# A change to a kernel

A Trainium2 kernel in Tile for eight cores. Each change is traced through the code before it is run; then its result is given, and at the end why.

## The reference

~~~python
import numpy as np
import jax
import jax.numpy as jnp
def _softmax(x, axis=-1):
    return jax.nn.softmax(x, axis=axis)
def _gelu(x):
    return jax.nn.gelu(x, approximate=True)
def _silu(x):
    return jax.nn.silu(x)
def _sigmoid(x):
    return jax.nn.sigmoid(x)
def _layernorm(x, axis=-1, eps=1e-05):
    m = jnp.mean(x, axis=axis, keepdims=True)
    v = jnp.var(x, axis=axis, keepdims=True)
    return (x - m) / jnp.sqrt(v + eps)
def _scatter_add(tgt, idx, src, axis=0):
    return tgt.at[idx].add(src)
def _segment_sum(src, seg, n):
    return jax.ops.segment_sum(src, seg, n)
kernel_name = 'mk_seq_postln_d1_jaxref_r8_5b0756'
def setup_float32(seed: int=0):
    np.random.seed(seed)
    _w = jnp.asarray
    def _L0_attn_setup():
        import jax, jax.numpy as jnp
        import numpy as np
        import math
        D_MODEL, D_C, D_R, NH = (128, 128, 32, 16)
        HD = D_MODEL // NH
        B, T = (2, 256)
        def _rope_tables(T, d_R):
            inv_freq = 1.0 / 10000.0 ** (jnp.arange(0, d_R, 2, dtype=jnp.float32) / d_R)
            t = jnp.arange(T, dtype=jnp.float32)
            freqs = jnp.outer(t, inv_freq)
            return (jnp.cos(freqs), jnp.sin(freqs))
        def _rotary_apply(x, cos, sin):
            d = x.shape[-1]
            x1, x2 = (x[..., :d // 2], x[..., d // 2:])
            return jnp.concatenate([x1 * cos - x2 * sin, x2 * cos + x1 * sin], axis=-1)
        key = jax.random.key(0)
        ks = jax.random.split(key, 8)
        s = lambda fan_in: 1.0 / math.sqrt(fan_in)
        return {'x': jax.random.normal(ks[0], (B, T, D_MODEL), jnp.float32), 'W_kv_down': jax.random.normal(ks[1], (D_MODEL, D_C), jnp.float32) * s(D_MODEL), 'W_k_up': jax.random.normal(ks[2], (D_C, D_MODEL), jnp.float32) * s(D_C), 'W_v_up': jax.random.normal(ks[3], (D_C, D_MODEL), jnp.float32) * s(D_C), 'W_q': jax.random.normal(ks[4], (D_MODEL, D_MODEL), jnp.float32) * s(D_MODEL), 'W_q_rope': jax.random.normal(ks[5], (D_MODEL, D_R), jnp.float32) * s(D_MODEL), 'W_k_rope': jax.random.normal(ks[6], (D_C, D_R), jnp.float32) * s(D_C), 'W_o': jax.random.normal(ks[7], (D_MODEL, D_MODEL), jnp.float32) * s(D_MODEL)}
    _L0_attn_in = _L0_attn_setup()
    def _L0_ffn_setup():
        import jax, jax.numpy as jnp
        import numpy as np
        TOP_K = 2
        def _gelu(x):
            return jax.nn.gelu(x, approximate=False)
        key = jax.random.key(0)
        ks = jax.random.split(key, 6)
        B, S, D, F, E = (2, 256, 128, 256, 8)
        sc_g = 1.0 / np.sqrt(D)
        def xav(k, shape, fan_in, fan_out):
            lim = np.sqrt(6.0 / (fan_in + fan_out))
            return jax.random.uniform(k, shape, jnp.float32, -lim, lim)
        return {'x': jax.random.normal(ks[0], (B, S, D), jnp.float32), 'Wg': xav(ks[1], (D, E), D, E), 'Wu': xav(ks[2], (E, D, F), D, F), 'Wd': xav(ks[3], (E, F, D), F, D), 'W1': xav(ks[4], (D, F), D, F), 'W2': xav(ks[5], (F, D), F, D)}
    _L0_ffn_in = _L0_ffn_setup()
    _d = {'L0_attn_x': _L0_attn_in['x'], 'L0_attn_W_kv_down': _L0_attn_in['W_kv_down'], 'L0_attn_W_k_up': _L0_attn_in['W_k_up'], 'L0_attn_W_v_up': _L0_attn_in['W_v_up'], 'L0_attn_W_q': _L0_attn_in['W_q'], 'L0_attn_W_q_rope': _L0_attn_in['W_q_rope'], 'L0_attn_W_k_rope': _L0_attn_in['W_k_rope'], 'L0_attn_W_o': _L0_attn_in['W_o'], 'L0_ffn_Wg': _L0_ffn_in['Wg'], 'L0_ffn_Wu': _L0_ffn_in['Wu'], 'L0_ffn_Wd': _L0_ffn_in['Wd'], 'L0_ffn_W1': _L0_ffn_in['W1'], 'L0_ffn_W2': _L0_ffn_in['W2']}
    _x0 = _d['L0_attn_x']
    _d['L0_attn_x'] = jax.random.normal(jax.random.fold_in(jax.random.key(0), 1), (32, 256, 128), dtype=_x0.dtype)
    del _x0
    return _d
def reference_float32(L0_attn_x, L0_attn_W_kv_down, L0_attn_W_k_up, L0_attn_W_v_up, L0_attn_W_q, L0_attn_W_q_rope, L0_attn_W_k_rope, L0_attn_W_o, L0_ffn_Wg, L0_ffn_Wu, L0_ffn_Wd, L0_ffn_W1, L0_ffn_W2):
    def _L0_attn_ref(x, W_kv_down, W_k_up, W_v_up, W_q, W_q_rope, W_k_rope, W_o):
        import jax, jax.numpy as jnp
        import numpy as np
        import math
        D_MODEL, D_C, D_R, NH = (128, 128, 32, 16)
        HD = D_MODEL // NH
        B, T = (2, 256)
        def _rope_tables(T, d_R):
            inv_freq = 1.0 / 10000.0 ** (jnp.arange(0, d_R, 2, dtype=jnp.float32) / d_R)
            t = jnp.arange(T, dtype=jnp.float32)
            freqs = jnp.outer(t, inv_freq)
            return (jnp.cos(freqs), jnp.sin(freqs))
        def _rotary_apply(x, cos, sin):
            d = x.shape[-1]
            x1, x2 = (x[..., :d // 2], x[..., d // 2:])
            return jnp.concatenate([x1 * cos - x2 * sin, x2 * cos + x1 * sin], axis=-1)
        Bb, Tt, _ = x.shape
        cos, sin = _rope_tables(Tt, D_R)
        cos = cos[None]
        sin = sin[None]
        c_kv = x @ W_kv_down
        k_rope = _rotary_apply(c_kv @ W_k_rope, cos, sin)
        k = (c_kv @ W_k_up).reshape(Bb, Tt, NH, HD)
        v = (c_kv @ W_v_up).reshape(Bb, Tt, NH, HD)
        q = (x @ W_q).reshape(Bb, Tt, NH, HD)
        q_rope = _rotary_apply(x @ W_q_rope, cos, sin)
        scale = math.sqrt(HD + D_R)
        scores = jnp.einsum('bqhd,bkhd->bhqk', q, k)
        scores = scores + jnp.einsum('bqr,bkr->bqk', q_rope, k_rope)[:, None]
        scores = scores / scale
        causal = jnp.triu(jnp.ones((Tt, Tt), dtype=bool), k=1)
        scores = jnp.where(causal[None, None], -jnp.inf, scores)
        w = jax.nn.softmax(scores, axis=-1)
        attn = jnp.einsum('bhqk,bkhd->bqhd', w, v).reshape(Bb, Tt, D_MODEL)
        return attn @ W_o
    def _L0_ffn_ref(x, Wg, Wu, Wd, W1, W2):
        import jax, jax.numpy as jnp
        import numpy as np
        TOP_K = 2
        def _gelu(x):
            return jax.nn.gelu(x, approximate=False)
        B, S, D = x.shape
        E = Wu.shape[0]
        T = B * S
        xt = x.reshape(T, D)
        probs = jax.nn.softmax(xt @ Wg, axis=-1)
        topv, topi = jax.lax.top_k(probs, TOP_K)
        topv = topv / jnp.sum(topv, axis=-1, keepdims=True)
        cw = jnp.zeros((T, E), x.dtype).at[jnp.arange(T)[:, None], topi].set(topv)
        h = _gelu(jnp.einsum('td,edf->tef', xt, Wu))
        y = jnp.einsum('tef,efd->ted', h, Wd)
        moe = jnp.einsum('ted,te->td', y, cw)
        shared = _gelu(xt @ W1) @ W2
        return (shared + moe).reshape(B, S, D)
    x = L0_attn_x
    x = _layernorm(x + _L0_attn_ref(x, L0_attn_W_kv_down, L0_attn_W_k_up, L0_attn_W_v_up, L0_attn_W_q, L0_attn_W_q_rope, L0_attn_W_k_rope, L0_attn_W_o), axis=-1)
    x = _layernorm(x + _L0_ffn_ref(x, L0_ffn_Wg, L0_ffn_Wu, L0_ffn_Wd, L0_ffn_W1, L0_ffn_W2), axis=-1)
    return x
_drawn_inputs = setup_float32
def setup_float32(seed=0):
    import zlib
    import numpy as np
    out = dict(_drawn_inputs(seed))
    spreads = {}
    factors = {}
    for name, (base, spread) in spreads.items():
        noise = np.random.default_rng([zlib.crc32(name.encode()), seed]).standard_normal(out[name].shape)
        drawn = base * np.exp(spread * noise) if base else spread * noise
        out[name] = jnp.asarray(drawn.astype(out[name].dtype))
    for name, factor in factors.items():
        out[name] = (out[name] * factor).astype(out[name].dtype)
    return out
def setup_inputs():
    return {k: jnp.asarray(v).astype(jnp.bfloat16) for k, v in setup_float32(0).items()}
def reference(**inputs):
    out = reference_float32(**{k: v.astype(jnp.float32) for k, v in inputs.items()})
    return jax.tree.map(lambda v: v.astype(jnp.bfloat16), out)
~~~

## The kernel

This version passes the check below.

~~~python
import math
from contextlib import ExitStack
import ml_dtypes
import numpy as np
import concourse.bass as bass
from concourse import mybir
AF = mybir.ActivationFunctionType
ALU = mybir.AluOpType
AX = mybir.AxisListType
BF = mybir.dt.bfloat16
F32 = mybir.dt.float32
I32 = mybir.dt.int32
ET = mybir.EngineType
PSUM = bass.MemoryType.PSUM
NB = 4
T = 256
D = 128
NH = 16
HD = 8
DR = 32
SCALE = 1.0 / math.sqrt(HD + DR)
EPS = 1e-5
def input_shard_spec():
    return {"L0_attn_x": (("core_a", "core_b", "hbm"), None, None)}
def _consts():
    inv = 1.0 / 10000.0 ** (np.arange(0, DR, 2, dtype=np.float32) / DR)
    fr = np.outer(np.arange(T, dtype=np.float32), inv).astype(np.float32)
    cos, sin = np.cos(fr).T, np.sin(fr).T
    tab = np.concatenate([cos, cos, -sin, sin] * 2, axis=0).astype(np.float32)
    p = np.arange(128)
    maskc = np.stack([((p % 64 >= 32) | ((p % 64) // 8 == j)) for j in range(4)], 1).astype(np.float32)
    f32 = np.concatenate([tab, maskc], axis=1)
    sel = np.zeros((128, 2, 128), np.float32)
    for r in range(2):
        for m in range(32):
            for h in range(2):
                sel[64 * h + m, h, 64 * r + 32 + m] = sel[64 * h + 32 + m, h, 64 * r + 32 + m] = 1
    sel = sel.reshape(128, 256)
    return f32, sel.astype(ml_dtypes.bfloat16)
def kernel(tc, ins, outs):
    nc = tc.nc
    out = outs[0]
    x = ins["L0_attn_x"]
    V, A, PE, G, SP = nc.vector, nc.scalar, nc.tensor, nc.gpsimd, nc.sync
    cf_np, sel_np = _consts()
    cf_d = nc.inline_tensor(cf_np, name="cf32")
    sel_d = nc.inline_tensor(sel_np, name="selbf")
    dsc = nc.dram_tensor("cwscratch", [NB, 16, 128], BF)
    with ExitStack() as es:
        sb = es.enter_context(tc.tile_pool(name="sb", bufs=1))
        wk = es.enter_context(tc.tile_pool(name="wk", bufs=2))
        pS = es.enter_context(tc.tile_pool(name="pS", bufs=2, space=PSUM))
        pO = es.enter_context(tc.tile_pool(name="pO", bufs=2, space=PSUM))
        pM = es.enter_context(tc.tile_pool(name="pM", bufs=2, space=PSUM))
        ev = sb.tile([128, NB, 8, 2 * D], BF, name="ev")
        with tc.manual_schedule(), ExitStack() as cs:
            _body(nc, tc, ins, out, x, V, A, PE, G, SP, cf_d, sel_d, dsc, sb, wk, pS, pO, pM, ev, cs)
def _body(nc, tc, ins, out, x, V, A, PE, G, SP, cf_d, sel_d, dsc, sb, wk, pS, pO, pM, ev, cs):
    def mtile(name):
        return pM.tile([128, 512], F32, name=name, tag="m")
    def mbf(name):
        return pM.tile([128, 1024], BF, name=name, tag="m")
    kD = nc.dram_tensor("fbk", [NB, 128, 2, T], BF)
    qD = nc.dram_tensor("fbq", [NB, 128, 2, 4, T], BF)
    vD = nc.dram_tensor("fbv", [NB, NH, T, HD], BF)
    xn = sb.tile([128, NB, 2, D], BF, name="xn")
    xs = sb.tile([128, NB, 2, D], BF, name="xs")
    xv = x.rearrange("b (p s) d -> p b s d", s=2)
    xnv = x.rearrange("b (s p) d -> p b s d", s=2)
    idt = sb.tile([128, 128], BF, name="idt")
    sel = sb.tile([128, 256], BF, name="sel")
    avg = sb.tile([128, 128], BF, name="avg")
    cf = sb.tile([128, 260], F32, name="cf")
    wkd = sb.tile([128, 128], BF, name="wkd")
    wkr = sb.tile([128, 160], BF, name="wkr")
    wvu = sb.tile([128, 128], BF, name="wvu")
    wq = sb.tile([128, 128], BF, name="wq")
    wqr = sb.tile([128, 32], BF, name="wqr")
    wo = sb.tile([128, 128], BF, name="wo")
    wgb = sb.tile([128, 8], BF, name="wgb")
    wu = sb.tile([128, 9, 256], BF, name="wu")
    wd = sb.tile([128, 9, 2, 128], BF, name="wd")
    wqE = sb.tile([128, 2, 2, 64], BF, name="wqE")
    wkE = sb.tile([128, 2, 2, 64], BF, name="wkE")
    wt = sb.tile([128, 128], BF, name="wt")
    wv = sb.tile([128, 128], BF, name="wv")
    epsb = sb.tile([128, 1], F32, name="epsb")
    vaug = sb.tile([128, 8, NH, 9], BF, name="vaug")
    pwm = sb.tile([128, 2], F32, name="pwm")
    pwn = sb.tile([128, 1], F32, name="pwn")
    pwe = sb.tile([128, 16], F32, name="pwe")
    warm = sb.tile([128, 512], BF, name="warm")
    xT = sb.tile([128, NB, T], BF, name="xT")
    kT = sb.tile([128, NB, 2, T], BF, name="kT")
    qm = sb.tile([128, NB, 2, 4, T], BF, name="qm")
    at = sb.tile([128, NB, 2, NH, HD], BF, name="at")
    aT = sb.tile([128, NB, T], BF, name="aT")
    z = sb.tile([128, NB, 2, D], BF, name="z")
    zT = sb.tile([128, NB, T], BF, name="zT")
    cwb = sb.tile([128, NB, 8, 2, 128], BF, name="cwb")
    cwa = sb.tile([128, NB, 8, 2], BF, name="cwa")
    wg4 = sb.tile([128, 4, 8], BF, name="wg4")
    tr = sb.tile([128, NB, T], BF, name="tr")
    rcp = sb.tile([128, NB, 2, NH], F32, name="rcp")
    badi = sb.tile([1, NB], I32, name="badi")
    onec = sb.tile([128, 1], BF, name="onec")
    yo = sb.tile([128, NB, 2, D], BF, name="yo")
    tab, maskc = cf[:, 0:256], cf[:, 256:260]
    idb = idt[:]
    SP.dma_start(out=xn[:, 0], in_=xnv[:, 0])
    A.dma_start(out=wkr[:, 0:128], in_=ins["L0_attn_W_k_up"][:, :])
    G.memset(idt[:], 0.0)
    G.affine_select(idt[:], idt[:], pattern=[[-1, 128]], compare_op=ALU.not_equal, fill=1.0, base=0, channel_multiplier=1)
    V.memset(warm[:], 0.0)
    V.memset(wqE[:], 0.0)
    V.memset(wkE[:], 0.0)
    SP.dma_start(out=wkd[:], in_=ins["L0_attn_W_kv_down"][:, :])
    A.dma_start(out=wkr[:, 128:160], in_=ins["L0_attn_W_k_rope"][:, :])
    G.dma_start(out=wvu[:], in_=ins["L0_attn_W_v_up"][:, :])
    SP.dma_start(out=wq[:], in_=ins["L0_attn_W_q"][:, :])
    A.dma_start(out=wqr[:], in_=ins["L0_attn_W_q_rope"][:, :])
    G.dma_start(out=sel[:], in_=sel_d[:, :])
    SP.dma_start(out=cf[:], in_=cf_d[:, :])
    A.preload_act_table_set("natural_log_exp_and_others")
    SP.dma_start_transpose(out=xT[:, 1:4].rearrange("d b t -> d (b t)"), in_=x[1:4].rearrange("b t d -> (b t) d"))
    SP.dma_start(out=wo[:], in_=ins["L0_attn_W_o"][:, :])
    SP.dma_start(out=wgb[:], in_=ins["L0_ffn_Wg"][:, :])
    SP.dma_start(out=xs[:], in_=xv)
    for b in range(NB):
        G.memset(vaug[:, 2 * b : 2 * b + 2, :, 8:9], 1.0)
    G.memset(onec[:], 1.0)
    G.memset(avg[:], 1.0 / 128)
    G.memset(pwm[:], -0.5)
    G.memset(pwn[:], -1.0)
    G.memset(pwe[:], math.e)
    V.memset(epsb[:], EPS)
    def dummy(n, k=512):
        dmy = mtile("dmy")
        for _ in range(n):
            PE.matmul(dmy[:, 0:k], warm[:, 0:128], warm[:, 0:k], start=True, stop=True)
    dummy(6)
    def xpose(b):
        px = mbf("px")
        for s in range(2):
            PE.transpose(px[:, s * 128 : s * 128 + 128], xn[:, b, s, :], idb)
        V.tensor_copy(xT[:, b, :], px[:, 0:256])
    def gate_setup():
        pt = mbf("pt")
        PE.transpose(pt[:, 0:128], wo[:], idb)
        woT = sb.tile([128, 128], BF, name="woT")
        V.tensor_copy(woT[:], pt[:, 0:128])
        pg = mtile("pg")
        PE.matmul(pg[:, 0:8], avg[:], wgb[:], start=True, stop=True)
        wgc = sb.tile([128, 8], F32, name="wgc")
        V.tensor_tensor(wgc[:], wgb[:], pg[:, 0:8], op=ALU.subtract)
        V.tensor_copy(wg4[:, 0], wgc[:])
        V.tensor_tensor(wg4[:, 1], wgc[:], wg4[:, 0], op=ALU.subtract)
        return woT
    def gate_setup2(woT):
        pw = mtile("pw")
        PE.matmul(pw[:, 0:8], woT[:], wg4[:, 0], start=True, stop=False)
        PE.matmul(pw[:, 0:8], woT[:], wg4[:, 1], start=False, stop=True)
        V.tensor_copy(wg4[:, 2], pw[:, 0:8])
        V.tensor_tensor(wg4[:, 3], pw[:, 0:8], wg4[:, 2], op=ALU.subtract)
    def proj_t(b):
        ptt = mtile("ptt")
        PE.matmul(ptt[:, 0:256], wt[:], xT[:, b, :], start=True, stop=True)
        V.tensor_tensor(tr[:, b], ptt[:, 0:256], tab, op=ALU.mult)
    qts = {}
    def proj_q(b, g):
        pq = mtile("pq")
        if g == 0:
            qts[b] = wk.tile([128, 2, T], BF, name="qT")
        PE.matmul(pq[:, 0:256], wqE[:, g].rearrange("p r c -> p (r c)"), xT[:, b, :], start=True, stop=False)
        PE.matmul(pq[:, 0:256], sel[:, 0:128], tr[:, b], start=False, stop=True)
        V.tensor_copy(qts[b][:, g], pq[:, 0:256])
    def proj_k(b, g):
        pk = mtile("pk")
        PE.matmul(pk[:, 0:256], wkE[:, g].rearrange("p r c -> p (r c)"), xT[:, b, :], start=True, stop=False)
        PE.matmul(pk[:, 0:256], sel[:, 128:256], tr[:, b], start=False, stop=True)
        V.tensor_copy(kT[:, b, g], pk[:, 0:256])
    def qmask(b, js=(0, 1, 2, 3)):
        for j in js:
            V.tensor_scalar(qm[:, b, :, j, :], qts[b][:], maskc[:, j : j + 1], None, op0=ALU.mult)
    def proj_v(b):
        pv = mtile("pv")
        for qt in range(2):
            PE.matmul(pv[:, qt * 128 : qt * 128 + 128], xT[:, b, qt * 128 : qt * 128 + 128], wv[:], start=True, stop=True)
        E = V.tensor_copy if b == 0 else A.copy
        E(vaug[:, 2 * b : 2 * b + 2, :, 0:8], pv[:, 0:256].rearrange("p (n h d) -> p n h d", n=2, h=NH))
    STEPS = [(b, g, kt, jp) for b in range(NB) for g in range(2) for (kt, jp) in ((0, 0), (0, 1), (1, 0))]
    prs = {}
    pos = {0: pO.tile([128, 512], F32, name="po", tag="o")}
    started = set()
    def scores(i):
        b, g, kt, jp = STEPS[i]
        s = pS.tile([128, 2, 512], F32, name="s")
        for r in range(2):
            rs = slice(64 * r, 64 * r + 64)
            rhs = qm[rs, b, g, 2 * jp : 2 * jp + 2, :] if kt == 0 else qm[rs, b, g, :, 128:256]
            PE.matmul(s[:, r, :], kT[rs, b, g, kt * 128 : kt * 128 + 128], rhs, start=True, stop=True, tile_position=(64 * r, 0))
        pr = wk.tile([128, 2, 512], BF, name="pr", bufs=6)
        A.activation(pr[:], s[:], AF.Exp, scale=SCALE)
        if kt == 0:
            dv = pr[:].rearrange("p r (j q) -> p (r j) q", q=256)[:, :, 0:128]
        else:
            dv = pr[:].rearrange("p r (j q) -> p (r j) q", q=128)
        n = 4 if kt == 0 else 8
        G.affine_select(dv, dv, pattern=[[0, n], [1, 128]], compare_op=ALU.is_ge, fill=0.0, base=0, channel_multiplier=-1)
        prs[i] = pr
    def pv_mm(i):
        b, g, kt, jp = STEPS[i]
        pr = prs.pop(i)
        first = i % 6 == 0
        if first:
            started.add(b)
        if first and b > 0:
            pos[b] = pO.tile([128, 512], F32, name="po", tag="o")
        po = pos[b][:, 0:288].rearrange("p (a h c) -> p a h c", a=2, h=NH)
        for r in range(2):
            for jj in range(2 if kt == 0 else 4):
                h = 8 * g + 4 * r + (2 * jp + jj if kt == 0 else jj)
                if kt == 0:
                    for qt in (1, 0):
                        c = jj * 256 + qt * 128
                        PE.matmul(po[:, qt, h, :], pr[:, r, c : c + 128], vaug[:, 2 * b, h, :], start=first, stop=(qt == 0), skip_group_check=True)
                        first = False
                else:
                    PE.matmul(po[:, 1, h, :], pr[:, r, jj * 128 : jj * 128 + 128], vaug[:, 2 * b + 1, h, :], start=False, stop=True, skip_group_check=True)
        if i % 6 == 5:
            rc = rcp[:, b].unsqueeze(3)
            V.reciprocal(rc, po[:, :, :, 8:9])
            V.tensor_tensor(at[:, b], po[:, :, :, 0:8], rc.to_broadcast([128, 2, NH, HD]), op=ALU.mult)
    cks = {}
    def check_a(b, n):
        rv = rcp[:, b : b + n].rearrange("p b a h -> p (b a h)")
        g1 = wk.tile([128, 32 * n], F32, name=f"g1_{n}")
        g2 = wk.tile([128, 32 * n], BF, name=f"g2_{n}")
        V.tensor_scalar(g1[:], rv, 1e-18, None, op0=ALU.is_gt)
        V.scalar_tensor_tensor(g2[:], rv, 1e18, g1[:], op0=ALU.is_lt, op1=ALU.mult)
        cks[b] = g2
    def check_b(b, n):
        pb = mtile("pb")
        PE.matmul(pb[0:1, 0 : 32 * n], onec[:], cks[b][:], start=True, stop=True)
        gs = wk.tile([1, 1], F32, name="gs")
        V.tensor_reduce(gs[:], pb[0:1, 0 : 32 * n], axis=AX.X, op=ALU.min)
        V.tensor_scalar(badi[:, b : b + 1], gs[:], 127.5, None, op0=ALU.is_gt)
    def guard(b, n):
        bad = nc.values_load(badi[:, b : b + 1], engines=[ET.Pool], min_val=0, max_val=1)
        with tc.If(bad != 0, preferred_fallthrough_block=False):
            for bb in range(b, b + n):
                exact_attention(bb)
    def exact_attention(b):
        def ft(shape, name, dt=F32):
            return wk.tile(shape, dt, name=name, bufs=1)
        G.dma_start(out=kD[b], in_=kT[:, b])
        G.dma_start(out=qD[b], in_=qm[:, b])
        for a in range(2):
            G.dma_start(out=vD[b][:, a * 128 : a * 128 + 128, :].rearrange("h p d -> p h d"), in_=vaug[:, 2 * b + a, :, 0:8])
        kr = ft([128, DR, T], "x_kr", BF)
        G.dma_start(out=kr[:], in_=kD[b, 32:64, 0, :].unsqueeze(0).to_broadcast([128, DR, T]))
        qr = ft([128, 2, DR], "x_qr", BF)
        q8 = ft([128, 2, NH, HD], "x_q8", BF)
        for a in range(2):
            G.dma_start(out=qr[:, a, :], in_=qD[b, 32:64, 0, 0, a * 128 : a * 128 + 128].rearrange("m p -> p m"))
            for h in range(NH):
                g, r, j = h // 8, (h // 4) % 2, h % 4
                row = 64 * r + 8 * j
                G.dma_start(out=q8[:, a, h, :], in_=qD[b, row : row + 8, g, j, a * 128 : a * 128 + 128].rearrange("m p -> p m"))
        tmp = ft([128, HD, T], "x_tmp")
        srope = ft([128, 2, T], "x_srope")
        def dot(dst, k, q):
            G.tensor_tensor(tmp[:], k, q.unsqueeze(2).to_broadcast([128, HD, T]), op=ALU.mult)
            for st in (4, 2, 1):
                G.tensor_tensor(tmp[:, 0:st], tmp[:, 0:st], tmp[:, st : 2 * st], op=ALU.add)
            G.tensor_tensor(dst, dst, tmp[:, 0], op=ALU.add)
        for a in range(2):
            G.memset(srope[:, a], 0.0)
            for c in range(0, DR, HD):
                dot(srope[:, a], kr[:, c : c + HD], qr[:, a, c : c + HD])
        k8 = ft([128, HD, T], "x_k8", BF)
        v8 = ft([128, T, HD], "x_v8", BF)
        sc = ft([128, 8, T], "x_sc")
        m = ft([128, 8, T], "x_m")
        d0 = ft([128, 8, T // 2], "x_d0")
        d1 = ft([128, 8, T // 2], "x_d1")
        def tree_sum(t, st):
            while st:
                G.tensor_tensor(t[:, :, 0:st], t[:, :, 0:st], t[:, :, st : 2 * st], op=ALU.add)
                st //= 2
        for g in range(2):
            for a in range(2):
                for hh in range(8):
                    row = 64 * (hh // 4) + 8 * (hh % 4)
                    G.dma_start(out=k8[:], in_=kD[b, row : row + 8, g, :].unsqueeze(0).to_broadcast([128, HD, T]))
                    G.tensor_copy(sc[:, hh], srope[:, a])
                    dot(sc[:, hh], k8[:], q8[:, a, 8 * g + hh, :])
                G.affine_select(sc[:], sc[:], pattern=[[0, 8], [-1, T]], compare_op=ALU.is_ge, fill=-3e38, base=128 * a, channel_multiplier=1)
                G.tensor_copy(m[:], sc[:])
                st = T // 2
                while st:
                    lo, hi, p, n = m[:, :, 0:st], m[:, :, st : 2 * st], d0[:, :, 0:st], d1[:, :, 0:st]
                    G.tensor_tensor(p, hi, lo, op=ALU.subtract)
                    G.tensor_scalar(p, p, 0.0, None, op0=ALU.is_gt)
                    G.tensor_scalar(n, p, -1.0, 1.0, op0=ALU.mult, op1=ALU.add)
                    G.tensor_tensor(hi, hi, p, op=ALU.mult)
                    G.tensor_tensor(lo, lo, n, op=ALU.mult)
                    G.tensor_tensor(lo, lo, hi, op=ALU.add)
                    st //= 2
                G.tensor_tensor(sc[:], sc[:], m[:, :, 0:1].to_broadcast([128, 8, T]), op=ALU.subtract)
                G.tensor_scalar(sc[:], sc[:], SCALE, None, op0=ALU.mult)
                G.tensor_tensor(sc[:], pwe[:, 0:1].unsqueeze(2).to_broadcast([128, 8, T]), sc[:], op=ALU.pow)
                G.tensor_copy(m[:], sc[:])
                tree_sum(m, T // 2)
                G.tensor_tensor(m[:, :, 0:1], m[:, :, 0:1], pwn[:].unsqueeze(2).to_broadcast([128, 8, 1]), op=ALU.pow)
                G.tensor_tensor(sc[:], sc[:], m[:, :, 0:1].to_broadcast([128, 8, T]), op=ALU.mult)
                for hh in range(8):
                    h = 8 * g + hh
                    G.dma_start(out=v8[:], in_=vD[b, h].unsqueeze(0).to_broadcast([128, T, HD]))
                    G.tensor_tensor(tmp[:], v8[:].rearrange("p k d -> p d k"), sc[:, hh].unsqueeze(1).to_broadcast([128, HD, T]), op=ALU.mult)
                    tree_sum(tmp, T // 2)
                    G.tensor_copy(at[:, b, a, h, :], tmp[:, :, 0])
    def fin1(b):
        pa = mbf("pa")
        for qt in range(2):
            PE.transpose(pa[:, qt * 128 : qt * 128 + 128], at[:, b, qt].rearrange("p h d -> p (h d)"), idb)
        if b < 2:
            V.tensor_copy(aT[:, b], pa[:, 0:256])
        else:
            A.copy(aT[:, b], pa[:, 0:256])
    fst = {}
    nds = {}
    def fin2a(b):
        pw = mtile("pw")
        av = aT[:, b].rearrange("h (p s) -> h s p", s=2)
        xTv = xT[:, b].rearrange("h (p s) -> h s p", s=2)
        for s in range(2):
            PE.matmul(pw[:, s * 128 : s * 128 + 128], av[:, s, :], wo[:], start=True, stop=True)
        for s in range(2):
            lg = pw[:, 256 + s * 8 : 264 + s * 8]
            PE.matmul(lg, xTv[:, s, :], wg4[:, 0], start=True, stop=False)
            PE.matmul(lg, xTv[:, s, :], wg4[:, 1], start=False, stop=False)
            PE.matmul(lg, av[:, s, :], wg4[:, 2], start=False, stop=False)
            PE.matmul(lg, av[:, s, :], wg4[:, 3], start=False, stop=True)
        lg = pw[:, 256:272].rearrange("p (s e) -> p s e", s=2)
        u = wk.tile([128, 2, D], F32, name="u")
        V.tensor_tensor(u[:], pw[:, 0:256].rearrange("p (s d) -> p s d", s=2), xs[:, b], op=ALU.add)
        st = wk.tile([128, 2, 6], F32, name="st")
        mv = wk.tile([128, 2, 2], F32, name="mv")
        for s in range(2):
            V.bn_stats(st[:, s], u[:, s])
        mx = wk.tile([128, 2, 8], F32, name="mx")
        for s in range(2):
            V.max(mx[:, s], lg[:, s])
        for s in range(2):
            V.bn_aggr(mv[:, s], st[:, s])
        dl = wk.tile([128, 2, 8], F32, name="dl")
        mk = wk.tile([128, 2, 8], F32, name="mk")
        if b < 1:
            V.tensor_tensor(dl[:], lg, mx[:, :, 0:1].to_broadcast([128, 2, 8]), op=ALU.subtract)
        else:
            V.tensor_tensor(dl[:], lg, mx[:, :, 0:1].to_broadcast([128, 2, 8]), op=ALU.is_ge)
            nd = wk.tile([128, 2, 1], F32, name="nd")
            V.tensor_tensor(nd[:], mx[:, :, 0:1], mx[:, :, 1:2], op=ALU.subtract)
            nds[b] = nd
        V.tensor_tensor(mk[:], lg, mx[:, :, 1:2].to_broadcast([128, 2, 8]), op=ALU.is_ge)
        fst[b] = [u, mv, dl, mk]
    def fin2b(b):
        u, mv, dl, mk = fst[b]
        rs = wk.tile([128, 2, 1], F32, name="rs")
        if b < 2:
            A.activation(rs[:], mv[:, :, 1:2], AF.Ln, bias=epsb[:])
            A.activation(rs[:], rs[:], AF.Exp, scale=-0.5)
        else:
            V.tensor_scalar(rs[:], mv[:, :, 1:2], EPS, None, op0=ALU.add)
            G.tensor_tensor(rs[:], rs[:], pwm[:].unsqueeze(2), op=ALU.pow)
        fst[b].append(rs)
    def fin2c(b):
        u, mv, dl, mk, rs = fst[b]
        if b < 1:
            V.tensor_tensor(dl[:], dl[:], rs[:].to_broadcast([128, 2, 8]), op=ALU.mult)
        else:
            V.tensor_tensor(nds[b][:], nds[b][:], rs[:], op=ALU.mult)
        for s in range(2):
            V.tensor_scalar(z[:, b, s], u[:, s], mv[:, s, 0:1], rs[:, s, 0:1], op0=ALU.subtract, op1=ALU.mult)
        ex = wk.tile([128, 2, 8], F32, name="ex")
        fst[b].append(ex)
    def fin2d(b):
        u, mv, dl, mk, rs, ex = fst[b]
        if b < 1:
            A.activation(ex[:], dl[:], AF.Exp)
        else:
            nd = nds[b]
            w2 = wk.tile([128, 2, 1], F32, name="w2")
            A.activation(nd[:], nd[:], AF.Tanh, scale=0.5)
            V.tensor_tensor(ex[:], dl[:], nd[:].to_broadcast([128, 2, 8]), op=ALU.mult)
            V.tensor_scalar(w2[:], nd[:], -0.5, 0.5, op0=ALU.mult, op1=ALU.add)
            for s in range(2):
                V.scalar_tensor_tensor(cwa[:, b, :, s], mk[:, s], w2[:, s], ex[:, s], op0=ALU.mult, op1=ALU.add)
            return
        V.tensor_tensor(ex[:], ex[:], mk[:], op=ALU.mult)
        sm = wk.tile([128, 2], F32, name="sm")
        V.reduce_sum(sm[:], ex[:], axis=AX.X)
        V.reciprocal(sm[:], sm[:])
        V.tensor_tensor(cwa[:, b].rearrange("p e s -> p s e"), ex[:], sm[:].unsqueeze(2).to_broadcast([128, 2, 8]), op=ALU.mult)
    def fin3(b):
        pz = mbf("pz")
        for s in range(2):
            PE.transpose(pz[:, s * 128 : s * 128 + 128], z[:, b, s], idb)
        if b < 2:
            V.tensor_copy(zT[:, b], pz[:, 0:256])
        else:
            A.copy(zT[:, b], pz[:, 0:256])
    def fin4(b):
        pc = mbf("pc")
        PE.transpose(pc[0:16, 0:128], cwa[:, b].rearrange("p e s -> p (e s)"), idb)
        cwT = wk.tile([16, 128], BF, name="cwT")
        V.tensor_copy(cwT[:], pc[0:16, 0:128])
        SP.dma_start(out=dsc[b], in_=cwT[:])
        SP.dma_start(out=cwb[:, b].rearrange("q e s p -> q (e s p)"), in_=dsc[b].flatten().unsqueeze(0).to_broadcast([128, 2048]))
    UNITS = [("ex", 0, e) for e in (0, 2, 4)] + [("sh", 0, 0), ("ex", 0, 6)] + [("ex", 1, e) for e in (0, 2, 4, 6)]
    UNITS += [("ex", 2, 0), ("ex", 2, 2), ("ex", 2, 4), ("ex", 2, 6), ("sh", 1, 0)]
    UNITS += [("hf", s, e) for s in range(2) for e in (0, 4)]
    POOL_UNITS = (4, 6)
    hts = {}
    pys = {}
    def up(i):
        kind, a, e = UNITS[i]
        pu = pS.tile([128, 2, 512], F32, name="s")
        h = wk.tile([128, 2, 512], BF, name="h", bufs=6)
        if kind == "sh":
            for ft in range(2):
                PE.matmul(pu[:, ft, :], wu[:, 8, ft * 128 : ft * 128 + 128], zT[:, 2 * a : 2 * a + 2, :], start=True, stop=True)
        elif kind == "ex":
            for k in range(2):
                for ft in range(2):
                    PE.matmul(pu[:, k, ft * 256 : ft * 256 + 256], wu[:, e + k, ft * 128 : ft * 128 + 128], zT[:, a, :], start=True, stop=True)
        else:
            for k in range(4):
                for ft in range(2):
                    c = (k % 2) * 256 + ft * 128
                    PE.matmul(pu[:, k // 2, c : c + 128], wu[:, e + k, ft * 128 : ft * 128 + 128], zT[:, 3, a * 128 : a * 128 + 128], start=True, stop=True)
        A.activation(h[:], pu[:], AF.Gelu)
        hts[i] = h
    def scale(i):
        kind, a, e = UNITS[i]
        h = hts[i]
        if kind == "sh":
            return
        h2 = wk.tile([128, 2, 512], BF, name="h2", bufs=6)
        if kind == "ex":
            E = G if i in POOL_UNITS else V
            E.tensor_tensor(
                h2[:].rearrange("f k (a t) -> f k a t", a=2),
                h[:].rearrange("f k (a t) -> f k a t", a=2),
                cwb[:, a, e : e + 2].rearrange("f k s p -> f k (s p)").unsqueeze(2).to_broadcast([128, 2, 2, 256]),
                op=ALU.mult,
            )
        else:
            V.tensor_tensor(
                h2[:].rearrange("f k2 (k a t) -> f (k2 k) a t", a=2, k=2),
                h[:].rearrange("f k2 (k a t) -> f (k2 k) a t", a=2, k=2),
                cwb[:, 3, e : e + 4, a, :].unsqueeze(2).to_broadcast([128, 4, 2, 128]),
                op=ALU.mult,
            )
        hts[i] = h2
    def get_py(b):
        if b in pys:
            return False
        pys[b] = pO.tile([128, 512], F32, name="po", tag="o")
        return True
    def down(i):
        kind, a, e = UNITS[i]
        h = hts.pop(i)
        if kind == "sh":
            for b in (2 * a, 2 * a + 1):
                first = get_py(b)
                for ft in range(2):
                    for s in range(2):
                        c = (b % 2) * 256 + s * 128
                        PE.matmul(pys[b][:, s * 128 : s * 128 + 128], h[:, ft, c : c + 128], wd[:, 8, ft, :], start=first, stop=False, skip_group_check=True)
                        first = False
        elif kind == "ex":
            first = get_py(a)
            for k in range(2):
                for ft in range(2):
                    for s in range(2):
                        c = ft * 256 + s * 128
                        PE.matmul(pys[a][:, s * 128 : s * 128 + 128], h[:, k, c : c + 128], wd[:, e + k, ft, :], start=first, stop=(e + k == 7 and ft == 1), skip_group_check=True)
                        first = False
        else:
            for k in range(4):
                for ft in range(2):
                    c = (k % 2) * 256 + ft * 128
                    PE.matmul(pys[3][:, a * 128 : a * 128 + 128], h[:, k // 2, c : c + 128], wd[:, e + k, ft, :], start=False, stop=(e + k == 7 and ft == 1), skip_group_check=True)
    fns = {}
    ccx = []
    def finish_a(b, ss, act):
        n = len(ss)
        s0 = ss[0]
        u2 = wk.tile([128, n, D], F32, name=f"u2_{n}")
        st = wk.tile([128, n, 6], F32, name=f"st_{n}")
        mv = wk.tile([128, n, 2], F32, name=f"mv_{n}")
        V.tensor_tensor(u2[:], pys[b][:, s0 * 128 : (s0 + n) * 128].rearrange("p (s d) -> p s d", s=n), z[:, b, s0 : s0 + n], op=ALU.add)
        for s in range(n):
            V.bn_stats(st[:, s], u2[:, s])
        for s in range(n):
            V.bn_aggr(mv[:, s], st[:, s])
        rs = wk.tile([128, n, 1], F32, name=f"rs_{n}")
        if act:
            A.activation(rs[:], mv[:, :, 1:2], AF.Ln, bias=epsb[:])
            A.activation(rs[:], rs[:], AF.Exp, scale=-0.5)
        else:
            V.tensor_scalar(rs[:], mv[:, :, 1:2], EPS, None, op0=ALU.add)
            G.tensor_tensor(rs[:], rs[:], pwm[:, 0:n].unsqueeze(2), op=ALU.pow)
        fns[b, s0] = (u2, mv, rs)
    def finish_b(b, ss, sem):
        n = len(ss)
        s0 = ss[0]
        u2, mv, rs = fns[b, s0]
        E = G if b < 2 else V
        for s in range(n):
            E.tensor_scalar(yo[:, b, s0 + s], u2[:, s], mv[:, s, 0:1], rs[:, s, 0:1], op0=ALU.subtract, op1=ALU.mult)
        if n == 2:
            evv = ev[:, b]
        else:
            evv = ev[:, b].rearrange("p r c -> p (r c)")[:, s0 * 1024 : s0 * 1024 + 1024].rearrange("p (r c) -> p r c", r=8)
        inc = ccx[0].remote_dma_broadcast_einops(
            evv, yo[:, b, s0 : s0 + n].rearrange("p s d -> p (s d)"), remote_sem=ccx[0].sems[sem], repeat="R p c -> S p R c"
        )
        ov = out.rearrange("(r b) (p s) d -> p b r s d", b=NB, s=2)[:, b, :, s0 : s0 + n, :]
        def store(split):
            ccx[0].wait_inc(ccx[0].sems[sem], inc, acquire=[evv])
            src = evv.rearrange("p r (s d) -> p r s d", s=n)
            if split:
                SP.dma_start(out=ov[:, 0:4], in_=src[:, 0:4])
                A.dma_start(out=ov[:, 4:8], in_=src[:, 4:8])
            else:
                SP.dma_start(out=ov, in_=src)
        return store
    def keep_warm(n, k=224):
        for _ in range(n):
            b = max(pos)
            PE.matmul(pos[b][:, 288 : 288 + k], warm[:, 0:128], warm[:, 0:k], start=b not in started, stop=True, skip_group_check=True)
    xpose(0)
    ptk = mbf("ptk")
    PE.transpose(ptk[:, 0:128], wkd[:], idb)
    wkdT = sb.tile([128, 128], BF, name="wkdT")
    V.tensor_copy(wkdT[:], ptk[:, 0:128])
    dummy(7, 128)
    V.tensor_copy(wt[:, 0:32], wqr[:])
    V.tensor_copy(wt[:, 32:48], wqr[:, 16:32])
    V.tensor_copy(wt[:, 48:64], wqr[:, 0:16])
    pf = mtile("pf")
    PE.matmul(pf[:, 0:160], wkdT[:], wkr[:], start=True, stop=True)
    V.tensor_copy(wt[:, 64:96], pf[:, 128:160])
    V.tensor_copy(wt[:, 96:112], pf[:, 144:160])
    V.tensor_copy(wt[:, 112:128], pf[:, 128:144])
    A.copy(wkE[:, :, :, 0:32], pf[:, 0:128].rearrange("p (g r c) -> p g r c", g=2, r=2))
    V.tensor_copy(wqE[:, :, :, 0:32], wq[:].rearrange("p (g r c) -> p g r c", g=2, r=2))
    dummy(5, 128)
    proj_t(0)
    pk = pS.tile([128, 2, 512], F32, name="s")
    pq0 = pM.tile([128, 512], F32, name="pq0", tag="m")
    pq1 = pM.tile([128, 512], F32, name="pq1", tag="m")
    pqs = (pq0, pq1)
    for g in range(2):
        PE.matmul(pk[:, g, 0:256], wkE[:, g].rearrange("p r c -> p (r c)"), xT[:, 0, :], start=True, stop=False)
        PE.matmul(pqs[g][:, 0:256], wqE[:, g].rearrange("p r c -> p (r c)"), xT[:, 0, :], start=True, stop=False)
    for g in range(2):
        PE.matmul(pk[:, g, 0:256], sel[:, 128:256], tr[:, 0], start=False, stop=True)
        PE.matmul(pqs[g][:, 0:256], sel[:, 0:128], tr[:, 0], start=False, stop=True)
    A.copy(kT[:, 0, 0, :], pk[:, 0, 0:256])
    for j in range(4):
        V.tensor_scalar(qm[:, 0, 0, j, :], pq0[:, 0:256], maskc[:, j : j + 1], None, op0=ALU.mult)
    A.copy(kT[:, 0, 1, :], pk[:, 1, 0:256])
    keep_warm(5)
    scores(0)
    pfv = pO.tile([128, 512], F32, name="po", tag="o")
    PE.matmul(pfv[:, 0:128], wkdT[:], wvu[:], start=True, stop=True)
    keep_warm(4)
    scores(1)
    V.tensor_copy(wv[:], pfv[:, 0:128])
    qt0 = wk.tile([128, T], BF, name="qt0")
    V.tensor_copy(qt0[:], pq1[:, 0:256])
    for j in range(4):
        V.tensor_scalar(qm[:, 0, 1, j, :], qt0[:], maskc[:, j : j + 1], None, op0=ALU.mult)
    SP.dma_start(out=wu[:, 8, :], in_=ins["L0_ffn_W1"][:, :])
    SP.dma_start(out=wd[:, 8], in_=ins["L0_ffn_W2"].rearrange("(a f) d -> f a d", f=128))
    SP.dma_start(out=wu[:, 0:8, :], in_=ins["L0_ffn_Wu"].rearrange("e d f -> d e f"))
    SP.dma_start(out=wd[:, 0:8], in_=ins["L0_ffn_Wd"].rearrange("e (a f) d -> f e a d", f=128))
    gsx = {}
    def open_cc():
        ccx.append(cs.enter_context(tc.collective(replica_groups=[list(range(8))], shared_outs=[ev[:]], sems=NB + 1)))
    def do_g1():
        gsx[0] = gate_setup()
    def do_g2():
        gate_setup2(gsx[0])
    bg = {}
    def add(i, f, *a):
        bg.setdefault(i, []).append((f, a))
    add(1, proj_t, 1)
    add(1, proj_v, 0)
    add(2, proj_q, 1, 0)
    add(2, proj_q, 1, 1)
    add(3, proj_k, 1, 0)
    add(3, qmask, 1, (0, 1))
    add(4, proj_k, 1, 1)
    add(4, qmask, 1, (2, 3))
    add(5, proj_v, 1)
    add(5, proj_t, 2)
    add(5, do_g1)
    add(6, proj_q, 2, 0)
    add(6, do_g2)
    add(7, proj_q, 2, 1)
    add(9, proj_k, 2, 0)
    add(9, qmask, 2, (0, 1))
    add(10, proj_k, 2, 1)
    add(10, qmask, 2, (2, 3))
    add(11, proj_v, 2)
    add(11, proj_t, 3)
    add(12, proj_q, 3, 0)
    add(13, proj_q, 3, 1)
    add(13, qmask, 3, (0, 1))
    add(14, check_a, 0, 2)
    add(15, proj_k, 3, 0)
    add(15, qmask, 3, (2, 3))
    add(15, check_b, 0, 2)
    add(16, guard, 0, 2)
    add(16, proj_k, 3, 1)
    add(30, open_cc)
    add(17, fin1, 0)
    add(17, proj_v, 3)
    add(18, fin2a, 0)
    add(19, fin2b, 0)
    add(19, fin2c, 0)
    add(20, fin2d, 0)
    add(20, check_a, 2, 1)
    add(21, fin3, 0)
    add(21, fin1, 1)
    add(22, fin4, 0)
    add(22, check_b, 2, 1)
    add(22, fin2a, 1)
    add(23, guard, 2, 1)
    add(23, fin2b, 1)
    add(23, fin2c, 1)
    add(24, fin2d, 1)
    add(25, fin3, 1)
    add(25, fin1, 2)
    add(26, check_a, 3, 1)
    add(26, fin4, 1)
    add(26, fin2a, 2)
    add(27, fin2b, 2)
    add(28, fin2c, 2)
    add(28, check_b, 3, 1)
    add(29, guard, 3, 1)
    add(29, fin2d, 2)
    add(30, fin3, 2)
    add(31, fin4, 2)
    add(31, fin1, 3)
    add(32, fin2a, 3)
    add(33, fin2b, 3)
    add(34, fin2c, 3)
    add(35, fin2d, 3)
    add(36, fin3, 3)
    add(36, fin4, 3)
    NS = len(STEPS)
    NU = len(UNITS)
    LAG, SLAG, MLAG = 3, 2, 4
    WARM = [2, 1, 0, 1, 1, 1] + [1, 1, 2, 1, 1, 1] + [1, 1, 2, 1, 1, 2] + [1, 2, 2, 2, 1, 2]
    stores = {}
    def do_send(i, b, ss, sem):
        stores[i + 3] = finish_b(b, ss, sem)
    for i in range(NS + NU + MLAG):
        if i < NS:
            if i > 1:
                scores(i)
        elif i - NS < NU:
            up(i - NS)
            if i - NS == NU - 1:
                A.preload_act_table_set("natural_log_exp_and_others")
        u = i - NS - SLAG
        if 0 <= u < NU:
            scale(u)
        if i < NS and i % 6 == 2:
            keep_warm(WARM[i])
        if 0 <= i - LAG < NS:
            pv_mm(i - LAG)
        if 1 < i < NS and i % 6 != 2:
            keep_warm(WARM[i])
        for f, a in bg.pop(i, []):
            f(*a)
        u = i - NS - MLAG
        if u >= 0:
            down(u)
            kind, a, e = UNITS[u]
            fb = 2 if kind == "sh" and a == 1 else a if kind == "ex" and e == 6 and a < 2 else None
            if fb is not None:
                finish_a(fb, [0, 1], False)
                add(i + 1, do_send, i + 1, fb, [0, 1], fb)
            if kind == "hf" and e == 4:
                finish_a(3, [a], a == 1)
                if a == 0:
                    add(i + 1, do_send, i + 1, 3, [0], 3)
                else:
                    do_send(i + 1, 3, [1], 4)
        if i in stores:
            stores.pop(i)(False)
    for k in sorted(stores):
        stores[k](k == max(stores))
    assert not bg
~~~

## The check

Each version is built for the chip and then run in the instruction-level simulator with its race detector on. The run must end, and the outputs must be finite and agree with the reference within bounds. A version can fail by a data race, a semaphore race, a deadlock, NaN or inf, wrong values, a read of memory that it has not written, or a refusal by the build. The simulator fills memory that was never written with NaN and refuses most reads of bytes that still belong to an earlier tile. Tile gives a tile its slot at its first write; tiles of one tag take their slots in the order in which the code first writes them, while other ready work may be reordered; a deadlock over slots is found when the kernel is built.

## Change 1, to the kernel above

~~~diff
--- before.py
+++ after.py
@@ -200,7 +200,7 @@
             rhs = qm[rs, b, g, 2 * jp : 2 * jp + 2, :] if kt == 0 else qm[rs, b, g, :, 128:256]
             PE.matmul(s[:, r, :], kT[rs, b, g, kt * 128 : kt * 128 + 128], rhs, start=True, stop=True, tile_position=(64 * r, 0))
         pr = wk.tile([128, 2, 512], BF, name="pr", bufs=6)
-        A.activation(pr[:], s[:], AF.Exp, scale=SCALE)
+        A.activation(pr[:], s[:], AF.Exp, scale=SCALE * 60)
         if kt == 0:
             dv = pr[:].rearrange("p r (j q) -> p (r j) q", q=256)[:, :, 0:128]
         else:
@@ -244,7 +244,7 @@
         PE.matmul(pb[0:1, 0 : 32 * n], onec[:], cks[b][:], start=True, stop=True)
         gs = wk.tile([1, 1], F32, name="gs")
         V.tensor_reduce(gs[:], pb[0:1, 0 : 32 * n], axis=AX.X, op=ALU.min)
-        V.tensor_scalar(badi[:, b : b + 1], gs[:], 127.5, None, op0=ALU.is_gt)
+        V.tensor_scalar(badi[:, b : b + 1], gs[:], 127.5, None, op0=ALU.is_lt)
     def guard(b, n):
         bad = nc.values_load(badi[:, b : b + 1], engines=[ET.Pool], min_val=0, max_val=1)
         with tc.If(bad != 0, preferred_fallthrough_block=False):
~~~

### Trace

1. The diff has two hunks.
   - In `scores`, the Exp scale goes from `SCALE` to `SCALE * 60`. This touches `s` (pS, two banks), `pr` (wk, 6 slots, bf16), and through them po, `rcp` and `at`.
   - In `check_b`, the last compare goes from `is_gt` to `is_lt`. This touches `badi[:, b : b + 1]` (I32) and the branch in `guard`.
   - No tile, tag, shape, semaphore or loop bound changes.

2. Are the new operands legal? `SCALE * 60` is 60/sqrt(40) = 9.487, a float immediate. The Trainium skill's ScalarE page gives `func(scale * in + bias)`, with the scale as an immediate or a pointer. `is_lt` already serves in `check_a` on VectorE. Space is unchanged. Closed.

3. Which way does the flag run?
   - `g1` is 1 where `rv > 1e-18`, and `g2` is `(rv < 1e18) * g1`, so 1 means healthy.
   - The matmul with `onec` (128 rows of 1.0) sums over partitions, and `V.tensor_reduce(... op=ALU.min)` gives 128 only if every entry is healthy.
   - Before the change, `is_gt 127.5` gave 1 for healthy sums, so `exact_attention` ran on healthy data.
   - After it, 1 means at least one unhealthy entry, which matches the name `bad`. The new sense is the sensible one.

4. How large is the Exp argument?
   - q and k entries have variance near 1: x is normal and the weights are scaled by 1/sqrt(128). A score sums 8 + 32 products, so its deviation is near 6.3.
   - Formerly the argument had deviation near 1. It now has deviation near 60.
   - fp32 exp leaves the finite range at about 88.7, or about 1.5 deviations. Several percent of roughly 2 million causal scores per core exceed that.
   - First trip, `scores(0)`: b=0, g=0, kt=0, jp=0, 2 x 512 columns on 128 partitions. Many elements of `pr` exceed the range. A middle trip (i=12, b=2) and the last (i=23, b=3) look alike. Overflow is practically certain.

5. Does the causal select remove them? `G.affine_select(dv, ...)` fills 0.0 only where the key index exceeds the query index. Allowed keys, and the unmasked half of each kt=0 block, keep their large values. Not closed.

6. What does `pv_mm` do with them?
   - Values of +inf multiply `vaug[:, 2 * b, h, :]`, whose first 8 columns have both signs and whose ninth is 1.0. The denominator is inf; a numerator is ±inf, or NaN where signs mix.
   - At i % 6 == 5, `V.reciprocal(rc, po[:, :, :, 8:9])` gives 0 for an inf denominator, and the product into `at` is inf * 0 = NaN.
   - In the other direction, query 0 has one key. With an argument below about -104 the sum is 0, the reciprocal inf, and the product 0 * inf = NaN.

7. Could the guard itself break on this? Denominators are sums of non-negative terms, so `rv` is 0, inf or positive, not NaN. `rv` = 0 fails `is_gt 1e-18`; `rv` = inf fails `is_lt 1e18`. Either makes `g2` 0, so a column sum falls to 127 or less and `badi` is 1. All three guards (0,2), (2,1), (3,1) fire. Closed.

8. Does the fallback erase the damage?
   - `exact_attention` reads `kT`, `qm` and `vaug`, none downstream of `pr`, and uses its own `SCALE`.
   - It subtracts the row maximum, so its powers stay at or below 1.
   - The last line, `G.tensor_copy(at[:, b, a, h, :], tmp[:, :, 0])`, over g, a, hh covers 2 x 16 heads, the whole of `at[:, b]`.
   - `fin1(b)` follows each guard: step 17 after 16, 21 for b=1, 25 after 23, 31 after 29. The po bank is started afresh by the py group, whose first matmul has start set. So the final output would be finite and right if the run got there.

9. Any new ordering? The branch is taken just as in the passing code, by the same Pool instructions with the same tiles. The flag still travels V, `badi`, `values_load`. No access pair is added, so a race or deadlock has no new source.

10. Weighing.
    - The riskiest new thing is non-finite data in `pr`, po and `at` from the first score steps, well before `guard` at step 16.
    - Wrong values are unlikely, because step 8 closes on the full rewrite of `at`.
    - The stated check fails a version for NaN or inf, and the values on the way are certain to be non-finite. How strictly intermediates are inspected is not shown, so a pass through the fallback remains possible.
    - Forecast: the run stops on the Exp output or the first arithmetic built on it.

Verdict before the run: it produces NaN or inf (chance of passing: 41 in 100).

### Result

The version produced NaN or inf.

~~~text
concourse.bass_interp.WorkerFailure: Worker process crashed during simulation: 1 (exit code 1), 2 (exit code 1), 3 (exit code 1), 4 (exit code 1), 5 (exit code 1), 6 (exit code 1), 7 (exit code 1), 8 (exit code 1)
Worker 1 raised bass_rust.NonfiniteError: dt.float32@s_248_set:[[1024, 128], [1, 1024]]_acted has 8906 nonfinite elements, 6.79473876953125%
(The other workers' errors are in this exception's `raised`, and on stderr.)
~~~

## Trying a fix

Step 4 found this: the `_acted` tile `s_248_set` has 128 x 1024 elements, 8906 of them (6.79%) nonfinite. With `SCALE * 60` and `is_lt` both kept, the repair must bound the Exp argument on both sides, closing step 6's overflow and zero denominator, yet leave `rcp` beyond the guard's limits.

~~~diff
--- before.py
+++ after.py
@@ -201,4 +201,5 @@
             PE.matmul(s[:, r, :], kT[rs, b, g, kt * 128 : kt * 128 + 128], rhs, start=True, stop=True, tile_position=(64 * r, 0))
         pr = wk.tile([128, 2, 512], BF, name="pr", bufs=6)
+        V.tensor_scalar(s[:], s[:], 8.0, -8.0, op0=ALU.min, op1=ALU.max)
         A.activation(pr[:], s[:], AF.Exp, scale=SCALE * 60)
         if kt == 0:
~~~

Arguments stay within 75.9, so exponentials lie between about 1e-33 and 1e33; sums of 256 and their reciprocals stay finite. Row maxima above 4.4 are common and push `rcp` below 1e-18, so every guard fires and `exact_attention` rewrites `at` from untouched operands, as in the passing kernel. The clamp needs no new tile. New risks are the in-place VectorE write to PSUM and the spelling `ALU.max`; both look small. Chance of passing: 90 in 100.

The patched version passed the check.

The run confirms that the clamp removes the nonfinite values while `SCALE * 60` and `is_lt` both stay; it was not run on a chip. That each guard fired is inferred: the clamped, scaled softmax is not the reference's, yet the outputs agree. The figure of 8906 elements comes from the message; step 4 only estimated several percent. The patch cures the fault that the message names. By the argument of step 8, the final outputs on a chip would not depend on it (not run). It flattens scores beyond 8 in magnitude and adds one VectorE pass over `s` before each Exp. The softmax built from `pr` stays wrong, and the attention that reaches the output still comes from `exact_attention`, as before the change. No other place needs mending.

## Why change 1 failed

The rule comes from the message: the simulator raises `NonfiniteError` on an activation result that is not finite, whatever reads it later. Before the change, `scale=SCALE` alone protected the Exp in `scores`: it kept the argument's deviation near 1, and no maximum is subtracted there. `guard` acts only after the Exp.

On a chip only the checker objects (not run): overflowed or vanishing denominators put `rv` outside 1e-18 to 1e18, `badi` becomes 1, and `exact_attention` rewrites all of `at[:, b]` from `kT`, `qm` and `vaug` before `fin1` reads it.

The trace in hindsight. Step 4 decided it: an argument deviation near 60 against 88.7 gives the several percent that the message shows. Recounted: 4 x 16 x 32896 = 2,105,344 causal scores per core, and 60/sqrt(40) = 9.487.

The first result settles the doubt in step 10 about how strictly intermediates are inspected: the activation result itself is tested, so the rescue in step 8 comes too late in the simulator. The patched version bears out steps 7 and 8 for finite but extreme denominators. The rescue from inf or zero denominators stays not run.

To carry over. When a change scales the argument of an Exp without subtracting a maximum, estimate its spread against about 88.7; a guard that later replaces the result does not help where the simulator tests the activation's own result.
